# A change to a kernel

A Trainium2 kernel in Tile. Each change is traced through the code before it is run; then its result is given, and at the end why.

## The inputs

From the reference program:

~~~python
kernel_name = 'mk_xattn_seq_d2_seqx_r2_f949a3'
~~~

The reference program's inputs, by name, type and shape:

~~~text
x: float32 [8, 100, 640]
ctx_2048: float32 [8, 722, 1024]
fside_S_0: float32 [100]
L0_xattn_Wq: float32 [640, 640]
L0_xattn_Wk: float32 [640, 1024]
L0_xattn_Wv: float32 [640, 1024]
L0_xattn_Wk_ip: float32 [640, 1024]
L0_xattn_Wv_ip: float32 [640, 1024]
L0_xattn_Wo: float32 [640, 640]
L0_xattn_bo: float32 [640]
L1_xattn_Wq: float32 [640, 640]
L1_xattn_Wk: float32 [1024, 640]
L1_xattn_Wv: float32 [1024, 640]
L1_xattn_Wk_ip: float32 [1024, 640]
L1_xattn_Wv_ip: float32 [1024, 640]
L1_xattn_Wout: float32 [640, 640]
L1_xattn_bout: float32 [640]
~~~

## The kernel

This version passes the check below. Lines that stand in the diff are not repeated here, as marked.

~~~python
import math
from contextlib import ExitStack
import concourse.bass as bass
import concourse.tile as tile
from concourse import mybir
from concourse.masks import make_identity
from concourse._compat import with_exitstack
F32 = mybir.dt.float32
AF = mybir.ActivationFunctionType
ALU = mybir.AluOpType
AX = mybir.AxisListType
P = 128
B = 8
S = 100
C = 640
CC = 1024
NT = 77
NI = 645
NL = NI - 5 * P
NK = NI + NT
KA = 512
KB = NK - KA
H = 20
D = C // H
NC_ = C // P
NCC = CC // P
NTAIL = NL + NT
# ... lines 28 to 36 stand in the diff
    tc: tile.TileContext,
    x_t: bass.AP,
    ip_t: bass.AP,
    text_t: bass.AP,
    left_t: bass.AP,
    text_n: bass.AP,
    mask: bass.AP,
    bias: bass.AP,
    wq: list,
    wkt: list,
    wvt: list,
    wki: list,
    wvi: list,
    wo: list,
    out: bass.AP,
):
    nc = tc.nc
# ... lines 54 to 69 stand in the diff
    mask_sb = const.tile([S, 2], F32, tag="mask", name="mask_sb")
    nc.vector.memset(mask_sb[:, 0:1], 1.0)
    def load_rows(pool, src, n, tag, name, bufs):
        tiles = []
        for k in range(n):
            t = pool.tile([P, C], F32, tag=tag, name=f"{name}_{k}", bufs=bufs)
# ... lines 76 to 92 stand in the diff
        if evac_turn[0]:
            nc.scalar.copy(dst, src)
# ... lines 95 to 105 stand in the diff
        xt = fp.tile([P, B, NC_, S], F32, tag="x", name="xt")
        wq0 = []
        nc.sync.dma_start(xt, x_t)
        for k in range(NC_):
            wq0 += load_rows(fp, wq[0][k * P : (k + 1) * P, :], 1, "wq", f"wq0_{k}", NC_)
        text_sb, wkt0 = [], []
        for k in range(NCC):
            t = fp.tile([P, B * NT], F32, tag="text", name=f"text_{k}", bufs=NCC)
            nc.sync.dma_start(t, text_t[k])
            text_sb.append(t)
            wkt0 += load_rows(fp, wkt[0][k * P : (k + 1) * P, :], 1, "wt", f"wkt0_{k}", 12)
        left_sb = fp.tile([P, NCC, B * NL], F32, tag="left", name="left_sb")
        nc.sync.dma_start(left_sb, left_t)
        nc.sync.dma_start(bias_sb, bias.rearrange("l p c -> p l c"))
        nc.sync.dma_start(mask_sb[:, 1:2], mask)
        for c in range(NC_):
            ps = ps_f.tile([P, 1024], F32, tag="f", name=f"psq_{c}")
            for g in range(2):
                for k in range(NC_):
                    nc.tensor.matmul(
                        ps[:, g * 512 : g * 512 + 4 * S],
                        lhsT=wq0[k][:, c * P : (c + 1) * P],
                        rhs=xt[:, 4 * g : 4 * g + 4, k, :],
                        start=(k == 0),
                        stop=(k == NC_ - 1),
                    )
            t = fp.tile([P, B * S], F32, tag="q", name=f"q0_{c}", bufs=2)
            nc.scalar.activation(
                t.rearrange("p (g n) -> p g n", g=2),
                ps.rearrange("p (g n) -> p g n", g=2)[:, :, : 4 * S],
# ... lines 136 to 142 stand in the diff
                ps = ps_f.tile([P, 1024], F32, tag="f", name=f"pskt_{l}_{c}")
                for g in range(2):
                    for k in range(NCC):
                        nc.tensor.matmul(
                            ps[:, g * 512 : g * 512 + half],
                            lhsT=w[k][:, c * P : (c + 1) * P],
                            rhs=text_sb[k][:, g * half : (g + 1) * half],
                            start=(k == 0),
                            stop=(k == NCC - 1),
                        )
                t = fp.tile([P, C], F32, tag="ev", name=f"kt_{l}_{c}", bufs=3)
                evac(
                    t[:, : 2 * half].rearrange("p (g n) -> p g n", g=2),
                    ps.rearrange("p (g n) -> p g n", g=2)[:, :, :half],
                )
                nc.gpsimd.dma_start(kt_d[l][c], t[:, : 2 * half])
        def rows_by_weights(lhs, w, m, name, dst):
            ps = ps_f.tile([P, 1024], F32, tag="f", name=f"ps{name}")
            for g in range(2):
                for k in range(NCC):
                    nc.tensor.matmul(
                        ps[:m, g * 512 : g * 512 + 320],
                        lhsT=lhs[k],
                        rhs=w[k][:, g * 320 : (g + 1) * 320],
                        start=(k == 0),
                        stop=(k == NCC - 1),
                    )
            t = fp.tile([P, C], F32, tag="ev", name=name, bufs=3)
            evac(
                t[:m].rearrange("p (g n) -> p g n", g=2),
                ps.rearrange("p (g n) -> p g n", g=2)[:m, :, :320],
            )
            nc.gpsimd.dma_start(dst, t[:m])
        def text_v(l, w):
            for r in range(0, B * NT, P):
                m = min(P, B * NT - r)
                rows_by_weights([t[:, r : r + m] for t in text_sb], w, m, f"vt_{l}_{r}", vt_d[l][r : r + m, :])
        def left_v(l, w):
            rows_by_weights([left_sb[:, k, :] for k in range(NCC)], w, B * NL, f"vl_{l}", vl_d[l])
        def wt(src, name):
            return load_rows(fp, src, NCC, "wt", name, 12)
        with tc.manual_schedule(engines={mybir.EngineType.PE}):
            wvt0 = wt(wvt[0], "wvt0")
            text_k(0, wkt0)
            text_v(0, wvt0)
            wkt1 = wt(wkt[1], "wkt1")
            text_k(1, wkt1)
            wvt1 = wt(wvt[1], "wvt1")
# ... lines 191 to 207 stand in the diff
    one = ctx.enter_context(tc.tile_pool(name="one", bufs=1))
    ks, vs, qs_, vts, sems, texts, kt5 = {}, {}, {}, {}, {}, {}, {}
    group_of = {u: (g, us.index(u)) for g, us in enumerate(GROUPS) for u in us}
    hsg, resg = {}, {}
# ... lines 212 to 219 stand in the diff
        t = tpool.tile([NTAIL, C], F32, tag="vt", name=f"vt_{u}")
# ... lines 221 to 273 stand in the diff
            )
        st = stat.tile([S, 3], F32, tag="sst", name=f"sst_{u}", bufs=2)
        tp = one.tile([S, NT], F32, tag="tp", name=f"tp_{u}")
        nc.vector.tensor_reduce(st[:, 0:1], ps[:S, :NT], AX.X, ALU.max, negate=True)
        nc.scalar.activation(tp, ps[:S, :NT], AF.Exp, bias=st[:, 0:1], accum_out=st[:, 1:2])
        nc.vector.reciprocal(st[:, 2:3], st[:, 1:2])
# ... lines 280 to 322 stand in the diff
            r, ps[:, :cols].rearrange("p (b s) -> p b s", s=S), bias_sb[:, l, c : c + 1], r, ALU.add, ALU.add
        )
# ... lines 325 to 345 stand in the diff
        if part == 0:
            pr[u, c] = ppool.tile([S, 4, NK], F32, tag="p", name=f"p_{u}_{c}")
            stats[u, c] = stat.tile([S, 14, 4], F32, tag="st", name=f"st_{u}_{c}")
        sc = ps_sc.tile([P, 4, 512], F32, tag="sc", name=f"sc_{u}_{c}_{part}")
        for i in range(4):
            rows = slice(32 * i, 32 * i + 32)
            nc.tensor.matmul(
                sc[:S, i, : k1 - k0], lhsT=qs_[u][rows, c, :], rhs=ks[u, c][rows, k0:k1], start=True, stop=True
            )
        p, st, l = pr[u, c], stats[u, c], u // B
        n = min(k1, NI) - k0
        if l == 0:
            nc.vector.tensor_reduce(st[:, part, :], sc[:S, :, :n], AX.X, ALU.max, negate=True)
        for i in range(4):
            if l == 0:
                img, sign = sc[:S, i, :n], 1.0
            else:
                img, sign = p[:, i, k0 : k0 + n], -1.0
                nc.vector.tensor_tensor_reduce(
                    out=img, in0=sc[:S, i, :n], in1=sems[u][:, k0 : k0 + n], scale=-1.0, scalar=3.0e38,
                    op0=ALU.add, op1=ALU.min, accum_out=st[:, part, i : i + 1],
                )
            nc.scalar.activation(
                p[:, i, k0 : k0 + n], img, AF.Exp, bias=st[:, part, i : i + 1], scale=sign,
                accum_out=st[:, 3 + part, i : i + 1],
            )
        if part == 0:
            return
        nc.vector.tensor_reduce(st[:, 2, :], sc[:S, :, n:KB], AX.X, ALU.max, negate=True)
        for i in range(4):
            nc.scalar.activation(
                p[:, i, NI:], sc[:S, i, n:KB], AF.Exp, bias=st[:, 2, i : i + 1], accum_out=st[:, 5, i : i + 1]
            )
        lo, f, rz, mul = st[:, 6, :], st[:, 7:9, :], st[:, 9:11, :], st[:, 11:13, :]
        nc.vector.tensor_tensor(lo, st[:, 0, :], st[:, 1, :], ALU.min)
        nc.vector.tensor_tensor(f, lo.unsqueeze(1).to_broadcast([S, 2, 4]), st[:, 0:2, :], ALU.subtract)
        nc.scalar.activation(f, f, AF.Exp)
        nc.vector.tensor_tensor(st[:, 3:5, :], st[:, 3:5, :], f, ALU.mult)
        nc.vector.tensor_tensor(st[:, 4, :], st[:, 3, :], st[:, 4, :], ALU.add)
        nc.vector.reciprocal(rz, st[:, 4:6, :])
        nc.vector.scalar_tensor_tensor(
            mul, f, mask_sb[:, l : l + 1], rz[:, 0:1, :].to_broadcast([S, 2, 4]), ALU.mult, ALU.mult
        )
        for i in range(4):
            nc.gpsimd.tensor_scalar(p[:, i, :KA], p[:, i, :KA], mul[:, 0, i : i + 1], None, ALU.mult)
        nc.vector.tensor_tensor(
            p[:, :, KA:NI], p[:, :, KA:NI], mul[:, 1, :].unsqueeze(2).to_broadcast([S, 4, NI - KA]), ALU.mult
        )
        nc.vector.tensor_tensor(
            p[:, :, NI:], p[:, :, NI:], rz[:, 1, :].unsqueeze(2).to_broadcast([S, 4, NT]), ALU.mult
        )
    pts = {}
    def transposes(u, c, j):
        if j == 0:
            pts[u, c] = one.tile([P, 6, 4 * S], F32, tag="pt", name=f"pt_{u}_{c}")
        rows = P if j < 5 else NTAIL
        ps = ps_pt.tile([P, 512], F32, tag="pt", name=f"pspt_{u}_{c}_{j}")
        for i in range(4):
            nc.tensor.transpose(
                ps[:rows, i * S : (i + 1) * S], pr[u, c][:, i, j * P : j * P + rows], ident[:S, :S]
            )
        dst, src = pts[u, c][:rows, j, :], ps[:rows, : 4 * S]
        if j % 3 == 2:
            nc.scalar.copy(dst, src)
        else:
            nc.vector.tensor_copy(dst, src)
# ... lines 412 to 425 stand in the diff
                nc.tensor.matmul(
# ... lines 427 to 539 stand in the diff
        for c in range(NC_):
            out_piece(len(GROUPS) - 1, c)
def kernel(
    x, ctx_2048, fside_S_0,
    L0_xattn_Wq, L0_xattn_Wk, L0_xattn_Wv, L0_xattn_Wk_ip, L0_xattn_Wv_ip, L0_xattn_Wo, L0_xattn_bo,
    L1_xattn_Wq, L1_xattn_Wk, L1_xattn_Wv, L1_xattn_Wk_ip, L1_xattn_Wv_ip, L1_xattn_Wout, L1_xattn_bout,
):
    import numpy as np
    import concourse.bacc as bacc
    from concourse.bass_utils import run_bass_kernel_spmd
    cx = np.asarray(ctx_2048)
    nc = bacc.Bacc("TRN2", target_bir_lowering=False, num_devices=1)
    arrays = {}
    def given(name, a):
        a = np.ascontiguousarray(a)
        arrays[name] = a
        return nc.dram_tensor(name, a.shape, mybir.dt.from_np(a.dtype), kind="ExternalInput").ap()
    x_t = given("x_t", np.asarray(x).reshape(B, S, NC_, P).transpose(3, 0, 2, 1))
    ip_t = given("ip_t", cx[:, NT:].transpose(0, 2, 1).reshape(B, NCC, P, NI))
    text_t = given("text_t", cx[:, :NT].transpose(2, 0, 1).reshape(NCC, P, B * NT))
    left_t = given("left_t", cx[:, NT + 5 * P :].transpose(2, 0, 1).reshape(NCC, P, B * NL).transpose(1, 0, 2))
    text_n = given("text_n", cx[:, :NT])
    mask = given("mask", np.asarray(fside_S_0).reshape(S, 1))
    bias = given(
        "bias", np.stack([np.asarray(L0_xattn_bo), np.asarray(L1_xattn_bout)]).reshape(2, NC_, P).transpose(0, 2, 1)
    )
    w = []
    for name, first, second in (
        ("wq", L0_xattn_Wq, L1_xattn_Wq),
        ("wkt", L0_xattn_Wk, L1_xattn_Wk),
        ("wvt", L0_xattn_Wv, L1_xattn_Wv),
        ("wki", L0_xattn_Wk_ip, L1_xattn_Wk_ip),
        ("wvi", L0_xattn_Wv_ip, L1_xattn_Wv_ip),
        ("wo", L0_xattn_Wo, L1_xattn_Wout),
    ):
        w.append([given(f"{name}0", np.asarray(first).T), given(f"{name}1", np.asarray(second))])
    out = nc.dram_tensor("out_0", (B, P, NC_, S), F32, kind="ExternalOutput").ap()
    with tile.TileContext(nc) as tc:
        two_layer_xattn(tc, x_t, ip_t, text_t, left_t, text_n, mask, bias, *w, out)
    r = run_bass_kernel_spmd(nc, [arrays], core_ids=[0])
    got = r.results[0]["out_0"]
    return np.ascontiguousarray(got.transpose(0, 3, 2, 1).reshape(B, S, C))
~~~

## The check

Each version is built for the chip and then run in the instruction-level simulator with its race detector on. The run must end, and the outputs must be finite and agree with the reference within bounds. A version can fail by a data race, a semaphore race, a deadlock, NaN or inf, wrong values, a read of memory that it has not written, or a refusal by the build. The simulator fills memory that was never written with NaN and refuses most reads of bytes that still belong to an earlier tile. Tile gives a tile its slot at its first write; tiles of one tag take their slots in the order in which the code first writes them, while other ready work may be reordered; a deadlock over slots is found when the kernel is built.

## Change 1, to the kernel above

~~~diff
--- before.py
+++ after.py
@@ -28,9 +28,14 @@
 SCALE = 1.0 / math.sqrt(D)
 SEM_SCALE = 0.5
 NU = 2 * B
-G0 = 3 * P
-GCOLS = ((0, G0), (G0, C))
-GROUPS = [[0, 1, 2, 3], [4, 5, 6, 7], [8, 9, 10, 11], [12, 13, 14], [15]]
+HC = C // 2
+HK = NCC // 2
+NB = 5
+BLOCKS = [(j * P, (j + 1) * P if j < NB - 1 else NI) for j in range(NB)]
+NX = NI - (NB - 1) * P
+BIG = [(0, 256), (256, 512), (512, NI)]
+PAIRS = [(2 * i, 2 * i + 1) for i in range(NU // 2 - 1)]
+GROUPS = [list(p) for p in PAIRS] + [[NU - 2], [NU - 1]]
 @with_exitstack
 def two_layer_xattn(
     ctx: ExitStack,
@@ -54,16 +59,18 @@
     PSUM = bass.MemoryType.PSUM
     const = ctx.enter_context(tc.tile_pool(name="const", bufs=1))
     wpool = ctx.enter_context(tc.tile_pool(name="w", bufs=1))
-    cpool = ctx.enter_context(tc.tile_pool(name="ctx", bufs=16))
+    cpool = ctx.enter_context(tc.tile_pool(name="ctx", bufs=2))
     dram = ctx.enter_context(tc.tile_pool(name="scratch", bufs=1, space=bass.MemoryType.DRAM))
     kt_d = [[dram.tile([P, B * NT], F32, tag=f"kt{l}_{c}", name=f"kt_d{l}_{c}") for c in range(NC_)] for l in range(2)]
     vt_d = [dram.tile([B * NT, C], F32, tag=f"vt{l}", name=f"vt_d{l}") for l in range(2)]
     vl_d = [dram.tile([B * NL, C], F32, tag=f"vl{l}", name=f"vl_d{l}") for l in range(2)]
-    x1_d = [dram.tile([P, 4, NC_, S], F32, tag=f"x1_{g}", name=f"x1_d{g}") for g in range(2)]
+    x1_d = [dram.tile([P, 2, NC_, S], F32, tag=f"x1_{g}", name=f"x1_d{g}") for g in range(B // 2)]
     q_d = [
-        [dram.tile([P, B, S], F32, tag=f"q0_{c}", name=f"q_d0_{c}") for c in range(NC_)],
-        [[dram.tile([P, 4, S], F32, tag=f"q1_{g}_{c}", name=f"q_d1_{g}_{c}") for c in range(NC_)] for g in range(2)],
+        [dram.tile([P, 2, NC_, S], F32, tag=f"q{l}_{g}", name=f"q_d{l}_{g}") for g in range(B // 2)] for l in range(2)
     ]
+    k_d = [dram.tile([P, NC_, NI], F32, tag=f"k_{u}", name=f"k_d{u}") for u in range(NU)]
+    v_d = [dram.tile([NB * P, C], F32, tag=f"v_{u}", name=f"v_d{u}") for u in range(NU)]
+    g_d = [dram.tile([NT, NI], F32, tag=f"g_{b}", name=f"g_d{b}") for b in range(B)]
     ident = const.tile([P, P], F32, tag="ident", name="ident")
     make_identity(nc, ident)
     bias_sb = const.tile([P, 2, NC_], F32, tag="bias", name="bias_sb")
@@ -76,17 +83,6 @@
             nc.sync.dma_start(t, src[k * P : (k + 1) * P, :])
             tiles.append(t)
         return tiles
-    def load_cols(src, n0, n1, tag, name):
-        t = wpool.tile([P, NCC, n1 - n0], F32, tag=tag, name=name)
-        nc.sync.dma_start(t, src.rearrange("(k p) n -> p k n", p=P)[:, :, n0:n1])
-        return t
-    def load_ctx(u):
-        tiles = []
-        for k in range(NCC):
-            t = cpool.tile([P, NI], F32, tag="ctx", name=f"ctx_{u}_{k}")
-            nc.sync.dma_start(t, ip_t[u % B, k])
-            tiles.append(t)
-        return tiles
     evac_turn = [0]
     def evac(dst, src):
         evac_turn[0] ^= 1
@@ -95,11 +91,41 @@
         else:
             nc.vector.tensor_copy(dst, src)
     W = {}
-    ctxs = {}
-    def load_wv(l, g):
-        W["v", g] = load_cols(wvi[l], *GCOLS[g], f"wv{g}", f"wvi{l}_{g}")
-    def load_wk(l, c):
-        W["k", c] = load_cols(wki[l], c * P, (c + 1) * P, f"wk{c}", f"wki{l}_{c}")
+    def load_quarters(kind, src, n):
+        rows = src.rearrange("(k p) n -> p k n", p=P)
+        for i in range(2):
+            for j in range(2):
+                load_quarter(kind, rows, n, i, j)
+    def load_quarter(kind, rows, n, i, j):
+        t = wpool.tile([P, HK, n], F32, tag=f"w{kind}{i}{j}", name=f"w{kind}{i}{j}")
+        nc.sync.dma_start(t, rows[:, HK * i : HK * (i + 1), n * j : n * (j + 1)])
+        W[kind, f"b{i + 1}{j + 1}"] = t
+    def weight_sums(kind, n):
+        b11, b12, b21, b22 = (W[kind, f"b{x}"] for x in ("11", "12", "21", "22"))
+        t2, t3, t4 = (wpool.tile([P, HK, n], F32, tag=f"w{kind}t{x}", name=f"w{kind}t{x}") for x in (2, 3, 4))
+        nc.vector.tensor_tensor(t3, b22, b12, ALU.subtract)
+        nc.vector.tensor_tensor(b12, b12, b11, ALU.subtract)
+        nc.vector.tensor_tensor(t2, b22, b12, ALU.subtract)
+        nc.vector.tensor_tensor(t4, b21, t2, ALU.subtract)
+        W[kind, "t1"], W[kind, "t2"], W[kind, "t3"], W[kind, "t4"] = b12, t2, t3, t4
+    def load_wv(l):
+        load_quarters("v", wvi[l], HC)
+        weight_sums("v", HC)
+    def load_wk(l):
+        load_quarters("k", wki[l], 2 * P)
+        weight_sums("k", 2 * P)
+        W["k", 4] = wpool.tile([P, NCC, P], F32, tag="wk4", name=f"wk4_{l}")
+        nc.sync.dma_start(W["k", 4], wki[l].rearrange("(k p) n -> p k n", p=P)[:, :, 4 * P :])
+    def load_x(us, n0, n1):
+        n = n1 - n0
+        if len(us) == 2:
+            t = cpool.tile([P, 2, NCC, NX], F32, tag="x", name=f"x_{us[0]}_{n0}")
+            for i, u in enumerate(us):
+                nc.sync.dma_start(t[:, i, :, :n], ip_t[u % B].rearrange("k p n -> p k n")[:, :, n0:n1])
+        else:
+            t = cpool.tile([P, NCC, 2 * NX], F32, tag="x", name=f"x_{us[0]}_{n0}")
+            nc.sync.dma_start(t[:, :, :n], ip_t[us[0] % B].rearrange("k p n -> p k n")[:, :, n0:n1])
+        return t
     with ExitStack() as es:
         fp = es.enter_context(tc.tile_pool(name="first", bufs=1))
         ps_f = es.enter_context(tc.tile_pool(name="ps_first", bufs=3, space=PSUM))
@@ -136,7 +162,10 @@
                 AF.Copy,
                 scale=SCALE,
             )
-            nc.gpsimd.dma_start(q_d[0][c], t.rearrange("p (b s) -> p b s", s=S))
+            for g in range(B // 2):
+                nc.gpsimd.dma_start(
+                    q_d[0][g][:, :, c, :], t[:, 2 * g * S : 2 * (g + 1) * S].rearrange("p (b s) -> p b s", s=S)
+                )
         def text_k(l, w):
             half = B * NT // 2
             for c in range(NC_):
@@ -191,17 +220,15 @@
             text_v(1, wvt1)
             left_v(0, wt(wvi[0], "wl0"))
             left_v(1, wt(wvi[1], "wl1"))
-            load_wk(0, 0)
-            ctxs[0] = load_ctx(0)
-            load_wv(0, 0)
-            load_wv(0, 1)
-            for c in range(1, NC_):
-                load_wk(0, c)
+            load_wv(0)
+            load_wk(0)
     ps_sc = ctx.enter_context(tc.tile_pool(name="ps_sc", bufs=1, space=PSUM))
     ps_pt = ctx.enter_context(tc.tile_pool(name="ps_pt", bufs=2, space=PSUM))
     ps_pj = ctx.enter_context(tc.tile_pool(name="ps_pj", bufs=2, space=PSUM))
-    vpool = ctx.enter_context(tc.tile_pool(name="v", bufs=5))
-    kpool = ctx.enter_context(tc.tile_pool(name="k", bufs=3))
+    spool = ctx.enter_context(tc.tile_pool(name="sums", bufs=1))
+    opool = ctx.enter_context(tc.tile_pool(name="made", bufs=2))
+    kpool = ctx.enter_context(tc.tile_pool(name="k", bufs=2))
+    vpool = ctx.enter_context(tc.tile_pool(name="v", bufs=2))
     tpool = ctx.enter_context(tc.tile_pool(name="tail", bufs=2))
     ppool = ctx.enter_context(tc.tile_pool(name="p", bufs=2))
     stat = ctx.enter_context(tc.tile_pool(name="stat", bufs=3))
@@ -212,8 +239,7 @@
     def load_q(u):
         l, b = divmod(u, B)
         t = tpool.tile([P, NC_, S], F32, tag="q", name=f"q_{u}")
-        for c in range(NC_):
-            nc.sync.dma_start(t[:, c, :], q_d[0][c][:, b, :] if l == 0 else q_d[1][b // 4][c][:, b % 4, :])
+        nc.sync.dma_start(t, q_d[l][b // 2][:, b % 2])
         qs_[u] = t
     def load_vt(u):
         l, b = divmod(u, B)
@@ -221,53 +247,217 @@
         nc.sync.dma_start(t[:NL], vl_d[l][b * NL : (b + 1) * NL, :])
         nc.sync.dma_start(t[NL:], vt_d[l][b * NT : (b + 1) * NT, :])
         vts[u] = t
+    def load_kv(u, c):
+        l, b = divmod(u, B)
+        t = kpool.tile([P, NK], F32, tag="k", name=f"k_{u}_{c}")
+        nc.sync.dma_start(t[:, :NI], k_d[u][:, c, :])
+        nc.sync.dma_start(t[:, NI:], kt_d[l][c][:, b * NT : (b + 1) * NT])
+        ks[u, c] = t
+        t = vpool.tile([P, NB, P], F32, tag="v", name=f"v_{u}_{c}")
+        nc.sync.dma_start(t, v_d[u].rearrange("(j p) n -> p j n", p=P)[:, :, c * P : (c + 1) * P])
+        vs[u, c] = t
     def load_sem(u):
         b = u % B
-        t = one.tile([NT, CC], F32, tag="textn", name=f"textn_{u}")
-        nc.sync.dma_start(t, text_n[b])
-        texts[u] = t
         t = one.tile([P, NC_, NT], F32, tag="kt5", name=f"kt5_{u}")
         for c in range(NC_):
             nc.sync.dma_start(t[:, c, :], kt_d[1][c][:, b * NT : (b + 1) * NT])
         kt5[u] = t
+        t = one.tile([NT, NI], F32, tag="g", name=f"g_{u}")
+        nc.sync.dma_start(t, g_d[b])
+        texts[u] = t
     def load_res(g):
         us = GROUPS[g]
         l, b = divmod(us[0], B)
-        t = one.tile([P, 4, NC_, S], F32, tag="res", name=f"res_{g}")
+        t = one.tile([P, 2, NC_, S], F32, tag="res", name=f"res_{g}")
         n = len(us)
         if l == 0:
             nc.sync.dma_start(t[:, :n], x_t[:, b : b + n])
         else:
-            nc.sync.dma_start(t[:, :n], x1_d[b // 4][:, b % 4 : b % 4 + n])
+            nc.sync.dma_start(t[:, :n], x1_d[b // 2][:, b % 2 : b % 2 + n])
         resg[g] = t
-    def v_piece(u, g, j):
-        n0, n1 = GCOLS[g]
-        n = n1 - n0
-        v = vpool.tile([P, n], F32, tag=f"v{g}", name=f"v{g}_{u}_{j}")
-        vs.setdefault((u, g), []).append(v)
-        ps = ps_pj.tile([P, 512], F32, tag="pj", name=f"psv_{u}_{g}_{j}")
-        for k in range(NCC):
-            nc.tensor.matmul(
-                ps[:, :n], lhsT=ctxs[u][k][:, j * P : (j + 1) * P], rhs=W["v", g][:, k, :],
-                start=(k == 0), stop=(k == NCC - 1),
-            )
-        nc.scalar.copy(v, ps[:, :n])
-    def k_tile(u, c):
-        l, b = divmod(u, B)
-        ks[u, c] = kpool.tile([P, NK], F32, tag="k", name=f"k_{u}_{c}")
-        nc.sync.dma_start(ks[u, c][:, NI:], kt_d[l][c][:, b * NT : (b + 1) * NT])
-    def k_piece(u, c, g):
-        n0, n1 = ((0, 323), (323, NI))[g]
-        ps = ps_pj.tile([P, 512], F32, tag="pj", name=f"psk_{u}_{c}_{g}")
-        for k in range(NCC):
-            nc.tensor.matmul(
-                ps[:, : n1 - n0], lhsT=W["k", c][:, k, :], rhs=ctxs[u][k][:, n0:n1],
-                start=(k == 0), stop=(k == NCC - 1),
-            )
-        nc.scalar.copy(ks[u, c][:, n0:n1], ps[:, : n1 - n0])
+    def product_ps(name):
+        return ps_pj.tile([P, 512], F32, tag="pj", name=name)
+    def seven(name, product, area):
+        c11, c12, c21, c22 = area
+        ps = {}
+        n = c11.free_size()
+        def flat(which):
+            a = ps[which][:, :n]
+            return a if len(c11.shape) == 2 else a.rearrange("p (r n) -> p r n", r=c11.shape[1])
+        def first():
+            ps["a"] = product_ps(f"{name}_a")
+            product(ps["a"], 1, False)
+            nc.scalar.copy(c11, flat("a"))
+        def sixth():
+            ps["b"] = product_ps(f"{name}_b")
+            product(ps["b"], 6, False)
+            nc.vector.tensor_tensor(c12, flat("b"), c11, ALU.add)
+        def second():
+            product(ps["a"], 2, True)
+            nc.scalar.copy(c11, flat("a"))
+        def seventh():
+            ps["c"] = product_ps(f"{name}_c")
+            product(ps["c"], 7, False)
+            nc.vector.tensor_tensor(c21, flat("c"), c12, ALU.add)
+        def fifth():
+            ps["d"] = product_ps(f"{name}_d")
+            product(ps["d"], 5, False)
+            nc.vector.tensor_tensor(c22, flat("d"), c21, ALU.add)
+        def fourth():
+            ps["e"] = product_ps(f"{name}_e")
+            product(ps["e"], 4, False)
+            nc.vector.tensor_tensor(c21, flat("e"), c21, ALU.add)
+        def third():
+            product(ps["d"], 3, True)
+            nc.vector.tensor_tensor(c12, flat("d"), c12, ALU.add)
+        return [first, sixth, second, seventh, fifth, fourth, third]
+    WHICH = {1: "b11", 2: "b21", 3: "b22", 4: "t4", 5: "t1", 6: "t2", 7: "t3"}
+    def pair_tasks(us):
+        l = us[0] // B
+        tasks, xs = [], {}
+        if l:
+            text = {}
+            def load_text():
+                text[0] = one.tile([P, NCC, 2 * NT], F32, tag="textt", name=f"textt_{us[0]}")
+                b = us[0] % B
+                nc.sync.dma_start(text[0], text_t.rearrange("k p n -> p k n")[:, :, b * NT : (b + 2) * NT])
+            tasks.append((0.0, load_text))
+        for j, (n0, n1) in enumerate(BLOCKS):
+            n = n1 - n0
+            sums, vo, ko = {}, {}, {}
+            def begin(j=j, n=n, sums=sums, vo=vo, ko=ko):
+                if j == 0:
+                    xs[0] = load_x(us, *BLOCKS[0])
+                if j + 1 < NB:
+                    xs[j + 1] = load_x(us, *BLOCKS[j + 1])
+                x = xs[j][:, :, :, :n]
+                t = spool.tile([P, 4, HK, NX], F32, tag="s", name=f"s_{us[0]}_{j}")
+                a11, a12, a21, a22 = (x[:, i, HK * h : HK * (h + 1)] for i in range(2) for h in range(2))
+                s1, s2, s3, s4 = (t[:, i, :, :n] for i in range(4))
+                nc.vector.tensor_tensor(s1, a21, a22, ALU.add)
+                nc.vector.tensor_tensor(s2, s1, a11, ALU.subtract)
+                nc.vector.tensor_tensor(s3, a11, a21, ALU.subtract)
+                nc.vector.tensor_tensor(s4, a12, s2, ALU.subtract)
+                sums.update({1: a11, 2: a12, 3: s4, 4: a22, 5: s1, 6: s2, 7: s3})
+                vo[0] = opool.tile([P, 2, C], F32, tag="vo", name=f"vo_{us[0]}_{j}")
+                ko[0] = opool.tile([P, 2, NC_, NX], F32, tag="ko", name=f"ko_{us[0]}_{j}")
+            def last_k(j=j, n=n, ko=ko):
+                ps = product_ps(f"psk4_{us[0]}_{j}")
+                for k in range(NCC):
+                    nc.tensor.matmul(
+                        ps[:, : 2 * n], lhsT=W["k", 4][:, k, :], rhs=xs[j][:, :, k, :n],
+                        start=(k == 0), stop=(k == NCC - 1),
+                    )
+                nc.scalar.copy(ko[0][:, :, 4, :n], ps[:, : 2 * n].rearrange("p (i n) -> p i n", i=2))
+            def text_by_image(i, j=j, n0=n0, n=n):
+                ps = ps_pt.tile([P, 512], F32, tag="pt", name=f"psg_{us[i]}_{j}")
+                for k in range(NCC):
+                    nc.tensor.matmul(
+                        ps[:NT, :n], lhsT=text[0][:, k, i * NT : (i + 1) * NT], rhs=xs[j][:, i, k, :n],
+                        start=(k == 0), stop=(k == NCC - 1),
+                    )
+                t = one.tile([NT, NX], F32, tag="gst", name=f"gst_{us[i]}_{j}", bufs=2)
+                nc.scalar.copy(t[:, :n], ps[:NT, :n])
+                nc.sync.dma_start(g_d[us[i] % B][:, n0 : n0 + n], t[:, :n])
+            def v_product(ps, which, go_on, sums=sums):
+                for k in range(HK):
+                    nc.tensor.matmul(
+                        ps[:, :HC], lhsT=sums[which][:, k, :P], rhs=W["v", WHICH[which]][:, k, :],
+                        start=(k == 0 and not go_on), stop=(k == HK - 1), skip_group_check=True,
+                    )
+            def k_product(ps, which, go_on, sums=sums, n=n):
+                for r in range(2):
+                    for k in range(HK):
+                        nc.tensor.matmul(
+                            ps[:, r * n : (r + 1) * n],
+                            lhsT=W["k", WHICH[which]][:, k, r * P : (r + 1) * P], rhs=sums[which][:, k, :],
+                            start=(r == 0 and k == 0 and not go_on), stop=(k == HK - 1), skip_group_check=True,
+                        )
+            def v_step(i, j=j, vo=vo, made={}, v_product=v_product):
+                if i == 0:
+                    o = vo[0]
+                    made[j] = seven(
+                        f"psv_{us[0]}_{j}", v_product, (o[:, 0, :HC], o[:, 0, HC:], o[:, 1, :HC], o[:, 1, HC:])
+                    )
+                made[j][i]()
+                if i == 6:
+                    for h, u in enumerate(us):
+                        nc.sync.dma_start(v_d[u][j * P : (j + 1) * P, :], vo[0][:, h])
+            def k_step(i, j=j, n0=n0, n=n, ko=ko, made={}, k_product=k_product):
+                if i == 0:
+                    o = ko[0]
+                    made[j] = seven(
+                        f"psk_{us[0]}_{j}", k_product,
+                        tuple(o[:, h, 2 * m : 2 * m + 2, :n] for h in range(2) for m in range(2)),
+                    )
+                made[j][i]()
+                if i == 6:
+                    for h, u in enumerate(us):
+                        nc.sync.dma_start(k_d[u][:, :, n0 : n0 + n], ko[0][:, h, :, :n])
+            tasks.append((0.0, begin))
+            tasks.append((3.6, last_k))
+            if l:
+                tasks += [(1.8, lambda i=i, f=text_by_image: f(i)) for i in range(2)]
+            tasks += [(2.15, lambda i=i, f=v_step: f(i)) for i in range(7)]
+            tasks += [(1.8, lambda i=i, f=k_step: f(i)) for i in range(7)]
+        return tasks
+    def single_tasks(u, cs, halves, with_text=False):
+        tasks, xs, text = [], {}, {}
+        def quarter(kind, k, h):
+            return W[kind, f"b{k // HK + 1}{h + 1}"][:, k % HK]
+        for m, (n0, n1) in enumerate(BIG):
+            n = n1 - n0
+            def begin(m=m):
+                if m == 0:
+                    xs[0] = load_x((u,), *BIG[0])
+                    if with_text:
+                        b = u % B
+                        text[0] = one.tile([P, NCC, 2 * NT], F32, tag="textt", name=f"textt_{u}")
+                        nc.sync.dma_start(
+                            text[0][:, :, :NT], text_t.rearrange("k p n -> p k n")[:, :, b * NT : (b + 1) * NT]
+                        )
+                if m + 1 < len(BIG):
+                    xs[m + 1] = load_x((u,), *BIG[m + 1])
+            def k_one(c, m=m, n0=n0, n=n):
+                ps = product_ps(f"psk1_{u}_{c}_{m}")
+                for k in range(NCC):
+                    w = W["k", 4][:, k] if c == 4 else quarter("k", k, c // 2)[:, c % 2 * P : (c % 2 + 1) * P]
+                    nc.tensor.matmul(
+                        ps[:, :n], lhsT=w, rhs=xs[m][:, k, :n], start=(k == 0), stop=(k == NCC - 1)
+                    )
+                t = opool.tile([P, 256], F32, tag="ko", name=f"ko1_{u}_{c}_{m}")
+                nc.scalar.copy(t[:, :n], ps[:, :n])
+                nc.sync.dma_start(k_d[u][:, c, n0 : n0 + n], t[:, :n])
+            def v_one(j, h, m=m, n0=n0):
+                ps = product_ps(f"psv1_{u}_{j}_{h}")
+                at = j * P - n0
+                for k in range(NCC):
+                    nc.tensor.matmul(
+                        ps[:, :HC], lhsT=xs[m][:, k, at : at + P], rhs=quarter("v", k, h),
+                        start=(k == 0), stop=(k == NCC - 1),
+                    )
+                t = opool.tile([P, HC], F32, tag="vo", name=f"vo1_{u}_{j}_{h}")
+                nc.scalar.copy(t, ps[:, :HC])
+                nc.sync.dma_start(v_d[u][j * P : (j + 1) * P, h * HC : (h + 1) * HC], t)
+            def text_one(m=m, n0=n0, n=n):
+                ps = ps_pt.tile([P, 512], F32, tag="pt", name=f"psg_{u}_{m}")
+                for k in range(NCC):
+                    nc.tensor.matmul(
+                        ps[:NT, :n], lhsT=text[0][:, k, :NT], rhs=xs[m][:, k, :n],
+                        start=(k == 0), stop=(k == NCC - 1),
+                    )
+                t = one.tile([NT, 2 * NX], F32, tag="gst", name=f"gst_{u}_{m}", bufs=2)
+                nc.scalar.copy(t[:, :n], ps[:NT, :n])
+                nc.sync.dma_start(g_d[u % B][:, n0 : n0 + n], t[:, :n])
+            tasks.append((0.0, begin))
+            tasks += [(0.0137 * n, lambda c=c, f=k_one: f(c)) for c in cs]
+            tasks += [(4.3, lambda j=j, h=h, f=v_one: f(j, h)) for j in range(n0 // P, n1 // P) for h in halves]
+            if with_text:
+                tasks.append((0.0137 * n, text_one))
+        return tasks
     sem_state = {}
     def sem_logits(u):
-        ps = ps_pj.tile([P, 512], F32, tag="pj", name=f"psm1_{u}")
+        ps = ps_pt.tile([P, 512], F32, tag="pt", name=f"psm1_{u}")
         for c in range(NC_):
             nc.tensor.matmul(
                 ps[:S, :NT], lhsT=qs_[u][:, c, :], rhs=kt5[u][:, c, :], start=(c == 0), stop=(c == NC_ - 1)
@@ -280,43 +470,33 @@
         nc.vector.tensor_scalar(tp, tp, st[:, 2:3], None, ALU.mult)
         sem_state[u] = tp
     def sem_transpose(u):
-        ps = ps_pj.tile([P, 512], F32, tag="pj", name=f"psm2_{u}")
+        ps = ps_pt.tile([P, 512], F32, tag="pt", name=f"psm2_{u}")
         nc.tensor.transpose(ps[:NT, :S], sem_state[u], ident[:S, :S])
         tpt = one.tile([NT, S], F32, tag="tpt", name=f"tpt_{u}")
         nc.scalar.copy(tpt, ps[:NT, :S])
-        sem_state[u] = (tpt, one.tile([P, NCC, S], F32, tag="qs", name=f"qs_{u}"))
-    def sem_query(u, g):
-        tpt, qs = sem_state[u]
-        ps = ps_pj.tile([P, 512], F32, tag="pj", name=f"psm3_{u}_{g}")
-        for k in range(4):
-            kk = 4 * g + k
-            nc.tensor.matmul(
-                ps[:, k * S : (k + 1) * S], lhsT=texts[u][:, kk * P : (kk + 1) * P], rhs=tpt, start=True, stop=True
-            )
-        nc.scalar.copy(qs[:, 4 * g : 4 * g + 4, :].rearrange("p k s -> p (k s)"), ps[:, : 4 * S])
+        sem_state[u] = tpt
     def sem_scores(u, g):
-        qs = sem_state[u][1]
         if g == 0:
             sems[u] = tpool.tile([S, NI], F32, tag="sem", name=f"sem_{u}")
         n0, n1 = ((0, 323), (323, NI))[g]
-        ps = ps_pj.tile([P, 512], F32, tag="pj", name=f"psm4_{u}_{g}")
-        for k in range(NCC):
-            nc.tensor.matmul(
-                ps[:S, : n1 - n0], lhsT=qs[:, k, :], rhs=ctxs[u][k][:, n0:n1], start=(k == 0), stop=(k == NCC - 1)
-            )
+        ps = ps_pt.tile([P, 512], F32, tag="pt", name=f"psm4_{u}_{g}")
+        nc.tensor.matmul(ps[:S, : n1 - n0], lhsT=sem_state[u], rhs=texts[u][:, n0:n1], start=True, stop=True)
         nc.scalar.activation(sems[u][:, n0:n1], ps[:S, : n1 - n0], AF.Copy, scale=SEM_SCALE * SCALE)
+    wos, qst = {}, {}
+    def load_wo(kind, src, g):
+        for c in range(NC_):
+            t = wpool.tile([P, NC_, P], F32, tag="wo", name=f"{kind}_{g}_{c}", bufs=2)
+            nc.sync.dma_start(t, src.rearrange("(k p) n -> p k n", p=P)[:, :, c * P : (c + 1) * P])
+            wos[kind, g, c] = t
     def out_piece(g, c):
         us = GROUPS[g]
         l, n = us[0] // B, len(us)
         res, cols = resg[g], len(us) * S
-        ps = ps_pj.tile([P, 512], F32, tag="pj", name=f"pso_{g}_{c}")
+        ps = ps_pt.tile([P, 512], F32, tag="pt", name=f"pso_{g}_{c}")
         for k in range(NC_):
             nc.tensor.matmul(
-                ps[:, :cols],
-                lhsT=W["o", l][k][:, c * P : (c + 1) * P],
-                rhs=hsg[g][:, k, :n, :].rearrange("p b s -> p (b s)"),
-                start=(k == 0),
-                stop=(k == NC_ - 1),
+                ps[:, :cols], lhsT=wos["o", g, c][:, k, :], rhs=hsg[g][:, :n, k, :],
+                start=(k == 0), stop=(k == NC_ - 1),
             )
         r = res[:, :n, c, :]
         nc.vector.scalar_tensor_tensor(
@@ -325,21 +505,22 @@
         if l:
             b = us[0] % B
             nc.gpsimd.dma_start(out.rearrange("b p c s -> p b c s")[:, b : b + n, c, :], r)
-        else:
-            nc.gpsimd.dma_start(x1_d[g][:, :, c, :], r)
+        elif c == NC_ - 1:
+            nc.gpsimd.dma_start(x1_d[g], res)
     def q_piece(g, c):
-        ps = ps_pj.tile([P, 512], F32, tag="pj", name=f"psq1_{g}_{c}")
+        if c == 0:
+            qst[g] = one.tile([P, 2, NC_, S], F32, tag="qst", name=f"qst_{g}")
+        ps = ps_pt.tile([P, 512], F32, tag="pt", name=f"psq1_{g}_{c}")
         for k in range(NC_):
             nc.tensor.matmul(
-                ps[:, : 4 * S],
-                lhsT=W["q"][k][:, c * P : (c + 1) * P],
-                rhs=resg[g][:, :, k, :],
-                start=(k == 0),
-                stop=(k == NC_ - 1),
-            )
-        t = one.tile([P, 4 * S], F32, tag="qst", name=f"qst_{g}_{c}", bufs=2)
-        nc.scalar.activation(t, ps[:, : 4 * S], AF.Copy, scale=SCALE)
-        nc.gpsimd.dma_start(q_d[1][g][c], t.rearrange("p (b s) -> p b s", s=S))
+                ps[:, : 2 * S], lhsT=wos["q", g, c][:, k, :], rhs=resg[g][:, :, k, :],
+                start=(k == 0), stop=(k == NC_ - 1),
+            )
+        nc.scalar.activation(
+            qst[g][:, :, c, :], ps[:, : 2 * S].rearrange("p (b s) -> p b s", s=S), AF.Copy, scale=SCALE
+        )
+        if c == NC_ - 1:
+            nc.gpsimd.dma_start(q_d[1][g], qst[g])
     pr, stats, sct = {}, {}, {}
     def scores(u, c, part):
         k0, k1 = ((0, KA), (KA, NK))[part]
@@ -412,14 +593,13 @@
     def values(u, c):
         g, at = group_of[u]
         if c == 0 and at == 0:
-            hsg[g] = one.tile([P, NC_, 4, S], F32, tag="hs", name=f"hs_{g}")
+            hsg[g] = one.tile([P, 2, NC_, S], F32, tag="hs", name=f"hs_{g}")
         pt = pts[u, c]
         ps = ps_pt.tile([P, 512], F32, tag="pt", name=f"pv_{u}_{c}")
-        n0 = c * P - GCOLS[c // 3][0]
         for j in range(6):
             for i in range(4):
                 if j < 5:
-                    lhs = vs[u, c // 3][j][:, n0 + i * D : n0 + (i + 1) * D]
+                    lhs = vs[u, c][:, j, i * D : (i + 1) * D]
                 else:
                     lhs = vts[u][:, (4 * c + i) * D : (4 * c + i + 1) * D]
                 rows = P if j < 5 else NTAIL
@@ -427,113 +607,112 @@
                     ps[32 * i : 32 * i + 32, :S], lhsT=lhs, rhs=pt[:rows, j, i * S : (i + 1) * S],
                     start=(j == 0), stop=(j == 5),
                 )
-        nc.vector.tensor_copy(hsg[g][:, c, at, :], ps[:, :S])
-    def period_work(u, p):
-        work = []
-        nu, kc = (u, p + 1) if p < 4 else (u + 1, 0)
+        nc.vector.tensor_copy(hsg[g][:, at, c, :], ps[:, :S])
+    def production():
+        plan = []
+        for i in range(1, len(PAIRS)):
+            tasks = pair_tasks(PAIRS[i])
+            if i == B // 2 - 1:
+                at = max(n for n, (t, _) in enumerate(tasks) if t == 2.15) + 1
+                tasks = tasks[:at] + [(0.0, lambda: load_wv(1))] + tasks[at:] + [(0.0, lambda: load_wk(1))]
+            plan.append((10 * (i - 1), 10 * i - 0.5, tasks))
+        def plain_weights():
+            for kind, src, n in (("v", wvi[1], HC), ("k", wki[1], 2 * P)):
+                load_quarter(kind, src.rearrange("(k p) n -> p k n", p=P), n, 0, 1)
+        u, n = NU - 2, 5 * (NU - 4)
+        plan.append((n, n + 9.5, [(0.0, plain_weights)] + single_tasks(u, (0, 1, 2), (0, 1), True)))
+        n += 10
+        plan.append((n, n + 1.5, single_tasks(u, (3, 4), ())))
+        plan.append((n + 1.5, n + 4.5, single_tasks(u + 1, (0,), (0,), True)))
+        n += 5
+        plan.append((n - 0.5, n + 0.5, single_tasks(u + 1, (1,), ())))
+        plan.append((n + 0.5, n + 1.5, single_tasks(u + 1, (2,), ())))
+        plan.append((n + 1.5, n + 2.5, single_tasks(u + 1, (3,), (1,))))
+        plan.append((n + 2.5, n + 3.5, single_tasks(u + 1, (4,), ())))
+        timed = []
+        for a, b, tasks in plan:
+            total, done = sum(t for t, _ in tasks), 0.0
+            for t, f in tasks:
+                timed.append((a + (b - a) * done / total, f))
+                done += t
+        return timed
+    def small_work(u, p):
+        at = [[] for _ in range(4)]
+        if p == 4 and NU > u + 1 >= B:
+            w = u + 1
+            at[0].append(lambda: sem_logits(w))
+            at[1].append(lambda: sem_transpose(w))
+            at[2] += [lambda g=g: sem_scores(w, g) for g in range(2)]
+        g = next((g for g, us in enumerate(GROUPS) if us[-1] == u - 1), None)
+        if g is not None and p == 1:
+            for i, c in enumerate(range(NC_)):
+                at[min(i, 3)].append(lambda c=c: out_piece(g, c))
+        if g is not None and g < B // 2 and p == 2:
+            for i, c in enumerate(range(NC_)):
+                at[min(i, 3)].append(lambda c=c: q_piece(g, c))
+        return at
+    def loads(u, p):
+        g = next((g for g, us in enumerate(GROUPS) if us[-1] == u - 1), None)
+        nu, np_ = (u, p + 1) if p < 4 else (u + 1, 0)
         if nu < NU:
-            work.append((9.1, lambda: k_tile(nu, kc)))
-            kp = [(4.56, lambda g=g: k_piece(nu, kc, g)) for g in range(2)]
-        else:
-            kp = []
-        work = [w for w in work]
-        vp = lambda u_, g, j: ((5.2, 3.5)[g], lambda: v_piece(u_, g, j))
-        if p == 4:
-            if u + 1 < NU:
-                v2 = [vp(u + 1, 0, 0), vp(u + 1, 0, 1)]
-                if u + 1 >= B:
-                    w = u + 1
-                    seq = [
-                        (1.0, lambda: sem_logits(w)), kp[0], (0.3, lambda: sem_transpose(w)), kp[1],
-                        (1.0, lambda: sem_query(w, 0)), (1.0, lambda: sem_query(w, 1)), v2[0],
-                        (4.56, lambda: sem_scores(w, 0)), (4.56, lambda: sem_scores(w, 1)), v2[1],
-                    ]
-                else:
-                    seq = kp + v2
-            else:
-                seq = []
-        elif p == 0:
-            seq = kp + [vp(u, 0, j) for j in (2, 3, 4)]
-        else:
-            seq = kp + [vp(u, 1, j) for j in ((0, 1), (2, 3), (4,))[p - 1]]
-            g = next((g for g, us in enumerate(GROUPS) if us[-1] == u - 1), None)
-            if g is not None and p == 1:
-                seq = [(3.4, lambda c=c: out_piece(g, c)) for c in range(NC_)] + seq
-            if g is not None and g < 2 and p == 2:
-                seq = seq + [(3.4, lambda c=c: q_piece(g, c)) for c in range(NC_)]
-        pre = [f for _, f in work[:1]] if nu < NU else []
-        return pre, seq
-    def loads(u, p):
-        l = u // B
-        g = next((g for g, us in enumerate(GROUPS) if us[-1] == u - 1), None)
+            load_kv(nu, np_)
         if p == 0:
-            if u + 1 < NU:
-                load_q(u + 1) if u + 1 < B else None
-            if u in [us[-1] for us in GROUPS]:
-                load_res([us[-1] for us in GROUPS].index(u))
-                W["o", l] = load_rows(wpool, wo[l], NC_, "wo", f"wo{l}_{u}", NC_)
-        if p == 1:
-            if u == B - 1:
-                load_wv(1, 0)
-            if u + 1 < NU:
-                load_vt(u + 1)
-                if u + 1 >= B:
-                    load_q(u + 1)
-                    load_sem(u + 1)
-                ctxs[u + 1] = load_ctx(u + 1)
-        if p == 2 and g is not None and g < 2:
-            W["q"] = load_rows(wpool, wq[1], NC_, "wo", f"wq1_{g}", NC_)
-        if u == B - 1:
-            if p >= 1:
-                load_wk(1, p - 1)
-            if p == 4:
-                load_wv(1, 1)
-        if u == B and p == 0:
-            load_wk(1, 4)
-    def spread(seq, n):
-        total, out_, acc, at = sum(t for t, _ in seq), [[] for _ in range(n)], 0.0, 0
-        for t, f in seq:
-            while at < n - 1 and acc + t / 2 > total * (at + 1) / n:
-                at += 1
-            out_[at].append(f)
-            acc += t
-        return out_
+            for i, us in enumerate(GROUPS):
+                if us[-1] == u:
+                    load_res(i)
+            if g is not None:
+                load_wo("o", wo[GROUPS[g][0] // B], g)
+        if p == 1 and g is not None and g < B // 2:
+            load_wo("q", wq[1], g)
+        if p == 3 and u + 1 < NU:
+            load_vt(u + 1)
+            load_q(u + 1)
+            if u + 1 >= B:
+                load_sem(u + 1)
     def run(fs):
         for f in fs:
             f()
     with tc.manual_schedule(engines={mybir.EngineType.PE}):
+        for _, f in pair_tasks(PAIRS[0]):
+            f()
         load_q(0)
         load_vt(0)
-        k_tile(0, 0)
-        k_piece(0, 0, 0)
-        k_piece(0, 0, 1)
-        v_piece(0, 0, 0)
-        v_piece(0, 0, 1)
+        load_kv(0, 0)
+        todo = production()
+        done = [0]
+        def make(until):
+            while done[0] < len(todo) and todo[done[0]][0] < until:
+                todo[done[0]][1]()
+                done[0] += 1
         last = None
         for u in range(NU):
             for p in range(NC_):
+                n = NC_ * u + p
+                at = small_work(u, p)
                 loads(u, p)
-                pre, seq = period_work(u, p)
-                places = spread(seq, 4)
-                run(pre)
                 scores(u, p, 0)
-                run(places[0])
+                make(n + 0.25)
+                run(at[0])
                 if last:
                     transposes(*last, 0)
                     transposes(*last, 1)
-                run(places[1])
+                make(n + 0.5)
+                run(at[1])
                 if last:
                     transposes(*last, 2)
                     transposes(*last, 3)
                 scores(u, p, 1)
-                run(places[2])
+                make(n + 0.75)
+                run(at[2])
                 if last:
                     transposes(*last, 4)
                     transposes(*last, 5)
-                run(places[3])
+                make(n + 1)
+                run(at[3])
                 if last:
                     values(*last)
                 last = (u, p)
+        load_wo("o", wo[1], len(GROUPS) - 1)
         for j in range(6):
             transposes(*last, j)
         values(*last)
~~~

### Trace

1. The diff, hunk by hunk.
 - Constants: `NB = 5`, `BLOCKS` (last 512..645), `BIG`, seven `PAIRS`, and `GROUPS` of pairs plus `[14]`, `[15]`.
 - DRAM scratch: `x1_d` and `q_d` per pair; new `k_d[u]` [128,5,645], `v_d[u]` [640,640], `g_d[b]` [77,645]. `cpool` goes to 2 bufs.
 - Weights: quarters and Winograd sums under tags `wv..`, `wk..`, `wk4`. `load_x` uses tag `x`.
 - First phase: `q_d[0]` is stored per pair; both weight sets of layer 0 are loaded.
 - Pools: `sums`, `made`, `k`, `v`.
 - Loads: `load_kv`, `load_sem` reading `g_d`, smaller `load_res`.
 - Producers: `seven`, `pair_tasks`, `single_tasks`, with PSUM tag `pj`; the semantic and output products move to `pt`.
 - `load_wo` with 2 slots; `out_piece`, `q_piece` and `values` take new layouts.
 - Driver: `production` gives each task a time; `make(until)` issues the tasks; `loads` issues the reads.

2. Algebra. With T1=b12-b11, T2=b22-T1, T3=b22-b12, the code's `t4` is b21-T2, the negative of the usual T4. `c12` = P6+P1, `c21` = P7 on top, `c22` = P5 on top, `c21` += P4, and `c12` += P5+P3 from bank `d`. `c11` is rewritten with P1+P2. All four quadrants come out right. `b12` is overwritten by T1, but `plain_weights` reloads quarter (0,1) of both kinds before `single_tasks` calls `quarter`. Closed.

3. PSUM. `k_product` starts only at r=0, k=0. Does r=1 overwrite rather than add to old data? The Trainium skill's PSUM page says a first matmul clears the written bits of the whole 2 KiB bank in the quadrants it writes, and a later one overwrites where a bit is clear. Columns n..2n therefore overwrite on their first matmul and add afterwards. `second` and `third` continue in `a` and `d` with the bits set. 2n is at most 266 columns. The two slots go a, b, then c after `sixth`, d after `second`, e after c is read: no cycle. Banks are 4 (`sc`) + 2 + 2 = 8.

4. Space, bytes per partition. Weights 7·5120 + 7·4096 + 4096 + 2·2560 = 73728; `x` 17024; sums 8512; made 20880; k 5776; v 5120; tail 14280; p 23104; stat about 700; `one` about 33484. With constants about 203200, against about 212992 usable. The first phase is lower, since its pool of about 94.6 KB replaces the later ones. It fits.

5. `wo` with 2 slots: the third load waits for `out_piece` to read the first tile. `load_kv` is traced ahead of `load_wo` in the same period, and other ready DMA work may be issued past the waiting loads, so the fixed PE order is not shown to close a cycle. `res` for group 7 waits for group 6's last read, which does not need it. No deadlock found.

6. Who writes `k_d[u]` before `load_kv(u, 0)` reads it? The read is `nc.sync.dma_start(t[:, :NI], k_d[u][:, c, :])`, all 645 columns. The write is `nc.sync.dma_start(k_d[u][:, :, n0 : n0 + n], ko[0][:, h, :, :n])`, only in `k_step` with `i == 6`, once per block. Pair (0,1) runs all of its tasks before `load_kv(0, 0)`, so units 0 and 1 are good.

7. Pair (2,3) is planned as `(10 * (i - 1), 10 * i - 0.5)` = (0, 9.5). A layer-0 block costs 3.6 + 7·2.15 + 7·1.8 = 31.25, five blocks 156.25. The very last task, `k_step(6)` of block 4, has done = 156.25 - 1.8 = 154.45, so its time is 9.5·154.45/156.25 = 9.39.

8. `load_kv(2, 0)` is called for u=1, p=4, so n=9. In the loop `loads(u, p)` comes before `scores(u, p, 0)` and `make(n + 0.25)`. The last call before it is `make(n + 1)` of period 8, which runs only tasks with time below 9. Is 9.39 below 9? It is not; the task is reached by `make(9.5)` in period 9, after the read has been traced.

9. Could Tile put the write first? Tile takes dependencies in program order. The load is an earlier read and the later store an overwrite of those bytes, so the store is held behind the load. It is not an unordered race. At that moment blocks 0 to 3 of `k_d[2]` have been written, but columns 512..644 have never been written by anything: `k_d[2]` has no other writer, and unit 2 uses it alone. The load reads 133 unwritten columns on all 128 partitions.

10. Is `v_d` alike? `v_step(6)` of block 4 has done = 125 + 3.6 + 12.9 = 141.5, time 8.60, below 9. Values are in time; keys are not.

11. A middle trip: pair (8,9), layer 1, block cost 34.85, total 174.25. The two text tasks of block 4 start at 7.80 and 7.89 after 30, and `load_sem(8)` comes at n=38, so `g_d[0]` is complete. The last `k_step` starts at 172.45/174.25·9.5 = 9.40, while `load_kv(8, 0)` is at n=39, so the same hole appears there.

12. Last trips: `single_tasks(14, ...)` covers 60 to 69.5. Its total is about 78.3 and the third `text_one` starts near 69.3, while `load_sem(14)` runs at u=13, p=3, n=68. `g_d[6]` is thus also read with columns 512..644 unwritten. This is later than the hole of step 8.

13. Weighing. The first fault met is the load in period 9, certain on every schedule because program order fixes it. The consumer is `scores(2, 0, 1)`, whose `ks[u, c][rows, k0:k1]` spans 512..722 and includes the unwritten columns; the simulator's NaN fill would then carry into the softmax. The root event is a read of DRAM scratch never written, so G is forecast, with E as the other face of the same fault.

Verdict before the run: it reads memory that it has not written, or goes out of bounds (chance of passing: 4 in 100).

### Result

The version produced NaN or inf.

~~~text
NonfiniteError: k_d2_94 has 17024 nan elements, 20.62015503875969%
~~~

## Trying a fix

Step 8 found this fault: 17024 is 128 partitions times the 133 columns of block 4, 20.62 % of the 128 by 645 elements read from `k_d[2]`. Every production store must be traced before the first read of the bytes that it writes; the windows of units 14 and 15 slip likewise.

~~~diff
--- before.py
+++ after.py
@@ -616,18 +616,18 @@
                 at = max(n for n, (t, _) in enumerate(tasks) if t == 2.15) + 1
                 tasks = tasks[:at] + [(0.0, lambda: load_wv(1))] + tasks[at:] + [(0.0, lambda: load_wk(1))]
-            plan.append((10 * (i - 1), 10 * i - 0.5, tasks))
+            plan.append((10 * (i - 1), 10 * i - 1, tasks))
         def plain_weights():
             for kind, src, n in (("v", wvi[1], HC), ("k", wki[1], 2 * P)):
                 load_quarter(kind, src.rearrange("(k p) n -> p k n", p=P), n, 0, 1)
         u, n = NU - 2, 5 * (NU - 4)
-        plan.append((n, n + 9.5, [(0.0, plain_weights)] + single_tasks(u, (0, 1, 2), (0, 1), True)))
+        plan.append((n, n + 8, [(0.0, plain_weights)] + single_tasks(u, (0, 1, 2), (0, 1), True)))
         n += 10
-        plan.append((n, n + 1.5, single_tasks(u, (3, 4), ())))
-        plan.append((n + 1.5, n + 4.5, single_tasks(u + 1, (0,), (0,), True)))
+        plan.append((n - 2, n, single_tasks(u, (3, 4), ())))
+        plan.append((n, n + 3, single_tasks(u + 1, (0,), (0,), True)))
         n += 5
-        plan.append((n - 0.5, n + 0.5, single_tasks(u + 1, (1,), ())))
-        plan.append((n + 0.5, n + 1.5, single_tasks(u + 1, (2,), ())))
-        plan.append((n + 1.5, n + 2.5, single_tasks(u + 1, (3,), (1,))))
-        plan.append((n + 2.5, n + 3.5, single_tasks(u + 1, (4,), ())))
+        plan.append((n - 2, n, single_tasks(u + 1, (1,), (1,))))
+        plan.append((n, n + 1, single_tasks(u + 1, (2,), ())))
+        plan.append((n + 1, n + 2, single_tasks(u + 1, (3,), ())))
+        plan.append((n + 2, n + 3, single_tasks(u + 1, (4,), ())))
         timed = []
         for a, b, tasks in plan:
~~~

Pair stores now precede period 10·i - 1. Unit 14's text ends before `load_sem` at 68, unit 15's before 73; its keys precede 74 to 78, and its second value half precedes the read of columns 256 to 383 at 76. Tile sizes and totals stay the same. The shifted interleaving could expose a slot cycle, and values and races past period 9 are still unseen; both weigh less than the closed holes. Chance of passing: 81 in 100.

The patched version passed the check.

The run passes, so the unwritten reads are closed; each retimed window was not tested alone, and the patched version was not run on a chip. This cures the fault: the stores now come before the loads. It gives up spread: unit 14's first tasks end at 68 instead of 69.5. Tracing `load_kv` after `make(n + 0.5)` would also put the store at 9.39 first.

## Why change 1 failed

The rule comes from the loop's program order and the check's NaN fill: Tile keeps a read ahead of an overwrite traced later, so a task's planned time counts only through the `make` that issues it. Before the change `k_piece` copied keys from PSUM straight into `ks[u, c]`, one period ahead of `scores`, with no DRAM round trip. A chip would be harmed: the key load is issued before the store, so it fetches whatever that DRAM held (not run).

The trace in hindsight. The forecast of a failure and of its fault was right; the verdict's class was a read of unwritten memory, while the run reported NaN, which step 13 named only as the other face of the same fault. Steps 7 and 8 decided it. Step 6 is too wide: its "only in `k_step` with `i == 6`" misses `k_one`, which writes `k_d[u]` for units 14 and 15; for `k_d[2]` it holds. Step 13's route into the softmax is not run: the message names `k_d2` itself. Step 5 rested on a guess about reordering; since the version built and ran, the result settles that no slot deadlock was found. Step 12's second hole holds by the arithmetic: `load_sem(14)` at 68 precedes the third `text_one` at about 69.28; in the patched version that task comes at about 67.81. Step 10's "Values are in time" holds for the pairs but not for unit 15: in the failing version `load_kv(15, 2)` at 76 reads half-1 columns of `v_d[15]`, planned only from 76.5 (by the plan's arithmetic, not reached in the run); the patched version plans them between 73 and 75.

To carry over. When a change stores intermediates in DRAM scratch from a timed task list, compare, for each load, the time of the last store into the bytes that it reads with the last `make` issued before it, since Tile follows the traced order and the load does not wait for a store that comes later. Other parts of the buffer may be stored afterwards: in the patched version `load_kv(15, 0)` at 74 precedes the stores of column blocks 2 to 4 of `k_d[15]`.
